# Expert-tile pipeline: earlier scatter-row computation, regrouped output-store semaphores and staging buffers around the runtime loop, and earlier reload of stored expert rows

A Trainium2 kernel in raw Bass, reviewed for correctness before it was run.

## The reference

~~~python
import numpy as np
import jax
import jax.numpy as jnp
def _softmax(x, axis=-1):
    return jax.nn.softmax(x, axis=axis)
def _gelu(x):
    return jax.nn.gelu(x, approximate=True)
def _silu(x):
    return jax.nn.silu(x)
def _sigmoid(x):
    return jax.nn.sigmoid(x)
def _layernorm(x, axis=-1, eps=1e-05):
    m = jnp.mean(x, axis=axis, keepdims=True)
    v = jnp.var(x, axis=axis, keepdims=True)
    return (x - m) / jnp.sqrt(v + eps)
def _scatter_add(tgt, idx, src, axis=0):
    return tgt.at[idx].add(src)
def _segment_sum(src, seg, n):
    return jax.ops.segment_sum(src, seg, n)
kernel_name = 'mk_adaln_d1_jaxref_r4_93bb07'
def setup_inputs(seed: int=0):
    np.random.seed(seed)
    _w = jnp.asarray
    def _L0_attn_setup():
        import jax, jax.numpy as jnp
        import numpy as np
        B, T = (4, 1024)
        D_MODEL, N_HEADS = (256, 16)
        N_SINKS, WINDOW = (4, 128)
        D_HEAD = D_MODEL // N_HEADS
        key = jax.random.key(seed)
        k1, k2, k3, k4, k5 = jax.random.split(key, 5)
        s = D_MODEL ** (-0.5)
        x = jax.random.normal(k1, (B, T, D_MODEL), dtype=jnp.float32)
        Wq = jax.random.normal(k2, (D_MODEL, D_MODEL), dtype=jnp.float32) * s
        Wk = jax.random.normal(k3, (D_MODEL, D_MODEL), dtype=jnp.float32) * s
        Wv = jax.random.normal(k4, (D_MODEL, D_MODEL), dtype=jnp.float32) * s
        Wo = jax.random.normal(k5, (D_MODEL, D_MODEL), dtype=jnp.float32) * s
        return {'x': x, 'Wq': Wq, 'Wk': Wk, 'Wv': Wv, 'Wo': Wo}
    _L0_attn_in = _L0_attn_setup()
    def _L0_ffn_setup():
        import jax, jax.numpy as jnp
        import numpy as np
        H = 256
        M = 128
        E = 16
        TOP_K = 2
        SCALE = 2.5
        NORM_TOPK = True
        B, S = (1, 256)
        def _moe(x, gate_w, w_gate, w_up, w_down, ws_gate, ws_up, ws_down):
            T = x.shape[0]
            shared = jax.nn.silu(x @ ws_gate) * (x @ ws_up) @ ws_down
            scores = jax.nn.sigmoid(x.astype(jnp.float32) @ gate_w.T.astype(jnp.float32))
            topk_w, topk_idx = jax.lax.top_k(scores, TOP_K)
            if NORM_TOPK and TOP_K > 1:
                topk_w = topk_w / (topk_w.sum(-1, keepdims=True) + 1e-20)
            topk_w = topk_w * SCALE
            route = jnp.zeros((T, E), topk_w.dtype).at[jnp.arange(T)[:, None], topk_idx].set(topk_w)
            g = jnp.einsum('th,ehm->etm', x, w_gate)
            u = jnp.einsum('th,ehm->etm', x, w_up)
            eo = jnp.einsum('etm,emh->eth', jax.nn.silu(g) * u, w_down)
            routed = jnp.einsum('te,eth->th', route.astype(x.dtype), eo)
            return routed + shared
        key = jax.random.key(seed)
        ks = jax.random.split(key, 8)
        std = 0.02
        return {'hidden_states': jax.random.normal(ks[0], (B, S, H), jnp.float32), 'gate_w': jax.random.normal(ks[1], (E, H), jnp.float32) * std, 'w_gate': jax.random.normal(ks[2], (E, H, M), jnp.float32) * std, 'w_up': jax.random.normal(ks[3], (E, H, M), jnp.float32) * std, 'w_down': jax.random.normal(ks[4], (E, M, H), jnp.float32) * std, 'ws_gate': jax.random.normal(ks[5], (H, M), jnp.float32) * std, 'ws_up': jax.random.normal(ks[6], (H, M), jnp.float32) * std, 'ws_down': jax.random.normal(ks[7], (M, H), jnp.float32) * std}
    _L0_ffn_in = _L0_ffn_setup()
    _L0_c = _w((lambda *s: np.random.randn(*s).astype(np.float32) * 0.05)(4, 256))
    _L0_wmod = _w((lambda *s: np.random.randn(*s).astype(np.float32) * 0.05)(256, 6 * 256) * 256 ** (-0.5))
    _d = {'L0_attn_x': _L0_attn_in['x'], 'L0_attn_Wq': _L0_attn_in['Wq'], 'L0_attn_Wk': _L0_attn_in['Wk'], 'L0_attn_Wv': _L0_attn_in['Wv'], 'L0_attn_Wo': _L0_attn_in['Wo'], 'L0_ffn_gate_w': _L0_ffn_in['gate_w'], 'L0_ffn_w_gate': _L0_ffn_in['w_gate'], 'L0_ffn_w_up': _L0_ffn_in['w_up'], 'L0_ffn_w_down': _L0_ffn_in['w_down'], 'L0_ffn_ws_gate': _L0_ffn_in['ws_gate'], 'L0_ffn_ws_up': _L0_ffn_in['ws_up'], 'L0_ffn_ws_down': _L0_ffn_in['ws_down'], 'L0_c': _L0_c, 'L0_wmod': _L0_wmod}
    _x0 = _d['L0_attn_x']
    _d['L0_attn_x'] = jax.random.normal(jax.random.fold_in(jax.random.key(seed), 1), (4, 1024, 256), dtype=_x0.dtype)
    del _x0
    return _d
def reference(L0_attn_x, L0_attn_Wq, L0_attn_Wk, L0_attn_Wv, L0_attn_Wo, L0_ffn_gate_w, L0_ffn_w_gate, L0_ffn_w_up, L0_ffn_w_down, L0_ffn_ws_gate, L0_ffn_ws_up, L0_ffn_ws_down, L0_c, L0_wmod):
    def _L0_attn_ref(x, Wq, Wk, Wv, Wo):
        import jax, jax.numpy as jnp
        import numpy as np
        B, T = (4, 1024)
        D_MODEL, N_HEADS = (256, 16)
        N_SINKS, WINDOW = (4, 128)
        D_HEAD = D_MODEL // N_HEADS
        b, t, d = x.shape
        def split_heads(h):
            return h.reshape(b, t, N_HEADS, D_HEAD).transpose(0, 2, 1, 3)
        q = split_heads(x @ Wq)
        k = split_heads(x @ Wk)
        v = split_heads(x @ Wv)
        sink_k, sink_v = (k[:, :, :N_SINKS], v[:, :, :N_SINKS])
        win_k = k[:, :, N_SINKS:][:, :, -WINDOW:]
        win_v = v[:, :, N_SINKS:][:, :, -WINDOW:]
        ctx_k = jnp.concatenate([sink_k, win_k], axis=2)
        ctx_v = jnp.concatenate([sink_v, win_v], axis=2)
        t_ctx = ctx_k.shape[2]
        scale = D_HEAD ** (-0.5)
        logits = jnp.einsum('bhqd,bhkd->bhqk', q, ctx_k) * scale
        rows = jnp.arange(t)[:, None]
        cols = jnp.arange(t_ctx)[None, :]
        mask = cols <= rows + (t_ctx - t)
        logits = jnp.where(mask, logits, -jnp.inf)
        w = jax.nn.softmax(logits, axis=-1)
        w = jnp.where(jnp.isnan(w), jnp.zeros_like(w), w)
        out = jnp.einsum('bhqk,bhkd->bhqd', w, ctx_v)
        out = out.transpose(0, 2, 1, 3).reshape(b, t, d)
        return out @ Wo
    def _L0_ffn_ref(hidden_states, gate_w, w_gate, w_up, w_down, ws_gate, ws_up, ws_down):
        import jax, jax.numpy as jnp
        import numpy as np
        H = 256
        M = 128
        E = 16
        TOP_K = 2
        SCALE = 2.5
        NORM_TOPK = True
        B, S = (1, 256)
        def _moe(x, gate_w, w_gate, w_up, w_down, ws_gate, ws_up, ws_down):
            T = x.shape[0]
            shared = jax.nn.silu(x @ ws_gate) * (x @ ws_up) @ ws_down
            scores = jax.nn.sigmoid(x.astype(jnp.float32) @ gate_w.T.astype(jnp.float32))
            topk_w, topk_idx = jax.lax.top_k(scores, TOP_K)
            if NORM_TOPK and TOP_K > 1:
                topk_w = topk_w / (topk_w.sum(-1, keepdims=True) + 1e-20)
            topk_w = topk_w * SCALE
            route = jnp.zeros((T, E), topk_w.dtype).at[jnp.arange(T)[:, None], topk_idx].set(topk_w)
            g = jnp.einsum('th,ehm->etm', x, w_gate)
            u = jnp.einsum('th,ehm->etm', x, w_up)
            eo = jnp.einsum('etm,emh->eth', jax.nn.silu(g) * u, w_down)
            routed = jnp.einsum('te,eth->th', route.astype(x.dtype), eo)
            return routed + shared
        b, s, h = hidden_states.shape
        x = hidden_states.reshape(-1, h)
        out = _moe(x, gate_w, w_gate, w_up, w_down, ws_gate, ws_up, ws_down)
        return out.reshape(b, s, h)
    x = L0_attn_x
    mod = (_silu(L0_c) @ L0_wmod).reshape(L0_c.shape[0], 6, 1, -1)
    sa, ca, ga, sb, cb, gb = (mod[:, 0], mod[:, 1], mod[:, 2], mod[:, 3], mod[:, 4], mod[:, 5])
    ga = (2 * (ga >= 0) - 1) * jnp.maximum(jnp.abs(ga), 0.25)
    gb = (2 * (gb >= 0) - 1) * jnp.maximum(jnp.abs(gb), 0.25)
    h = _layernorm(x, axis=-1) * (1 + ca) + sa
    x = x + ga * _L0_attn_ref(h, L0_attn_Wq, L0_attn_Wk, L0_attn_Wv, L0_attn_Wo)
    h = _layernorm(x, axis=-1) * (1 + cb) + sb
    x = x + gb * _L0_ffn_ref(h, L0_ffn_gate_w, L0_ffn_w_gate, L0_ffn_w_up, L0_ffn_w_down, L0_ffn_ws_gate, L0_ffn_ws_up, L0_ffn_ws_down)
    return x
_drawn_inputs = setup_inputs
def setup_inputs(seed=0):
    import zlib
    import numpy as np
    out = dict(_drawn_inputs(seed))
    spreads = {}
    factors = {'L0_attn_Wq': 3.3,
     'L0_attn_Wk': 3.25,
     'L0_ffn_gate_w': 8.0,
     'L0_ffn_w_gate': 8.0,
     'L0_ffn_w_up': 8.0,
     'L0_ffn_w_down': 8.0,
     'L0_ffn_ws_gate': 8.0,
     'L0_ffn_ws_up': 8.0,
     'L0_ffn_ws_down': 8.0}
    for name, (base, spread) in spreads.items():
        noise = np.random.default_rng([zlib.crc32(name.encode()), seed]).standard_normal(out[name].shape)
        drawn = base * np.exp(spread * noise) if base else spread * noise
        out[name] = jnp.asarray(drawn.astype(out[name].dtype))
    for name, factor in factors.items():
        out[name] = (out[name] * factor).astype(out[name].dtype)
    return out
~~~

## The kernel before

This version passed the check below.

Parts that the change does not touch are left out, as marked.

~~~python
from contextlib import ExitStack
import concourse.bass as bass
from concourse import mybir
ALU = mybir.AluOpType
ACT = mybir.ActivationFunctionType
AX = mybir.AxisListType
F32 = mybir.dt.float32
BF16 = mybir.dt.bfloat16
I32 = mybir.dt.int32
U32 = mybir.dt.uint32
ds = bass.ds
SP, PE = mybir.EngineType.SP, mybir.EngineType.PE
P = 128
MASKED = -1e30
EPS = 1e-5
SATURATED = 16.6355
UNROLL = 4
def bass_adaln_attention_moe(nc, x, wq, wk, wv, wo, gate_w, w_gate, w_up, w_down, ws_gate, ws_up,
                             ws_down, cond, w_mod, out):
    B, T, D = x.shape
    NE, _, M = w_gate.shape
    H, SINKS, WINDOW = 16, 4, 128
    DH = D // H
    SCALE = DH ** -0.5
    TOPK, ROUTE_SCALE = 2, 2.5
    C = D // P
    CH = H // C
    HG = H // 4
    TPB = T // P
    TILES = B * TPB
    GROUP = 4
    GPB = TPB // GROUP
    CAP = B * T // P + 1
    MAX_TILES = (B * T * TOPK - NE) // P + NE
    MAX_TILES += -MAX_TILES % UNROLL
    MIN_TILES = B * T * TOPK // P
    SURE = MIN_TILES + UNROLL
    SPARE = SURE + 2 * UNROLL - MIN_TILES
    TABLE = MAX_TILES + UNROLL
    ROWS = (NE * CAP + SPARE) * P
    NB = B * SINKS
    DA = DH + 1
    DX = D + 2
    NPAD = NE + SPARE
    HALVES = B * GPB
    SEG = HALVES * NE
    PER_HALF = GROUP * P * TOPK // P
    PART = GROUP // 2
    PARTS = HALVES + 1
    EARLY = 3 * UNROLL
    FULL_BY = 3
    EARLY_AT = HALVES - GPB
    TABLE_AT = 4
    assert ((FULL_BY + 1) * GROUP * P * TOPK - NE * (P - 1)) / P > EARLY - 1
    ROUND = 2.0 ** 23
    NR = NE + 2 * M
    assert WINDOW == P and D == 2 * P and M == P and H * SINKS == 64
    with ExitStack() as ctx:
        def sb(name, shape, dt=F32):
            return ctx.enter_context(nc.sbuf_tensor(name, shape, dt))
        def sem(name):
            return ctx.enter_context(nc.semaphore(name))
        slots = nc.dram_tensor("slots", (ROWS, DX), F32, kind="Internal").ap()
        ys = nc.dram_tensor("ys", (TOPK * B * T + NPAD * P, D), F32, kind="Internal").ap()
        mod_rows_out = nc.dram_tensor("mod_rows_out", (B, 4 * D), F32, kind="Internal").ap()
        bank = [ctx.enter_context(nc.psum_tensor(f"bank{i}", [P, 512], F32)) for i in range(8)]
# ... lines 67 to 104 left out
        GA, SB_, CB, GB = range(4)
        def normed(b, n):
            last = TPB - 2 if b == 0 else TPB - 1
            return (slice(0, 2), slice(2, last), slice(TPB - 1, TPB), slice(last, TPB - 1))[n]
        def norm_of(b, j):
            return 0 if j < 2 else 2 if j == TPB - 1 else 3 if b == 0 and j == TPB - 2 else 1
        norms = ["a0", "00", "10", "a1", "30", "01", "20", "11"]
        for b in range(1, B):
            norms += [f"a{b + 1}", f"0{b + 1}", f"2{b}", f"1{b + 1}"] if b + 1 < B else [f"2{b}"]
        def scale_no(b, j):
            return b * (TPB - 1) + j
        def norm_no(b, n):
            return norms.index(f"{n}{b}") + 1
        PT_BANK = 6, 6, 4, 6, 5
        mod_bc = sb("mod_bc", [P, B * 4 * D])
# ... lines 120 to 140 left out
        HV = 8
# ... lines 142 to 182 left out
        slot_f = sb("slot_f", [P, TOPK, GROUP])
        slot_i = sb("slot_i", [P, TOPK, TPB], I32)
        val_all = sb("val_all", [P, TOPK, TILES])
        e_neg = sb("e_neg", [P, TOPK * TILES])
# ... lines 187 to 203 left out
        full_sel = wmod_flat[:, 6 * P:6 * P + 2 * EARLY * NE].rearrange("p (n t e) -> p n t e", n=2, t=EARLY)
        full_sum = table_mem[5][:, 0:2 * EARLY].rearrange("p (n t) -> p n t", n=2)
        seg_sum = sb("seg_sum", [P, 2])
        seg_val = sb("seg_val", [P, 2])
        seg_diag = sb("seg_diag", [P, 2, P], BF16)
        n_fours = sb("n_fours", [1, 2])
        silu_first = sb("silu_first", [1, 1])
        tab = sb("tab", [1, 2 * TABLE], I32)
        misc = sb("misc", [1, NE + 1], I32)
        xt = p_flat[:, 0:UNROLL * DX].rearrange("p (k d) -> p k d", d=DX)
        first_xt = [p_flat[:, n * DX:(n + 1) * DX] for n in range(H * P // DX)]
        first_xt += [wmod_flat[:, 12 * P + n * DX:12 * P + (n + 1) * DX] for n in range(EARLY - len(first_xt))]
        def xt_tile(t):
            return first_xt[t] if t < EARLY else xt[:, t % UNROLL, :]
        def xt_loads(t):
            return max(t // UNROLL + 1, EARLY // UNROLL) * 16
        pt_flat = pt_win[:].rearrange("p h n -> p (h n)")
        y_sb = [pt_flat[:, k * D:(k + 1) * D] for k in range(UNROLL)]
        y_more = sb("y_more", [P, UNROLL, D])
        y_sb += [y_more[:, k, :] for k in range(UNROLL)]
        row_i = sb("row_i", [P, SURE + UNROLL], I32)
        PAIR = 2
        PAIRS = TILES // PAIR
        AHEAD = 2 * (HALVES - 2) - 1
        got_mem = [h_flat[:, n * 1024:(n + 1) * 1024] for n in range(2)]
        got_mem += [wmod_flat[:, n * 1024:(n + 1) * 1024] for n in range(3)] + [pt_flat[:, 1024:2048]]
        RING = len(got_mem)
        got_mem = [got_mem[p % RING] for p in range(AHEAD)]
        got_mem += [w_gu[:, n * 1024:(n + 1) * 1024] for n in range(PAIRS - AHEAD)]
        got_pair = [m.rearrange("p (t n d) -> p t n d", t=PAIR, n=TOPK) for m in got_mem]
        LAG = 2 * UNROLL
        def half_loaded(h):
            started = lambda h: (h + 1) * PER_HALF + NE
            return started(h) if h >= FULL_BY else min(started(h) + EARLY, started(FULL_BY))
        def weigh_at(t):
            d, odd = divmod(t - half_loaded(0) - LAG - 2, 2)
            return d if d >= 0 and not odd and d < TILES else None
        KEEP = half_loaded(0) + 2 * LAG + UNROLL
        def first_bank(d):
            return bank[4] if d < HEAD else bank[d % 2]
        HEAD = sum(weigh_at(t) is not None for t in range(SURE))
        names = """
        ld_cond ld_wmod ld_small ld_wqk ld_wv ld_ws ld_exp pad_dmas
        const setup_ps cond_ready mod_rows mod_ready ld_wmod_rows ld_last
        col_ready mod_out mod_first mod_in sm_gate_sb
        sm_veps sm_rs sm_xnr sm_chain sm_hr sm_kqr sm_vr sm_ps sm_sub sm_exp sm_ptr
        sm_or sm_otr sm_done
        at_ch at_xn at_xnt at_h at_q at_k at_v at_qs at_ks at_vs at_log at_sub
        at_exp at_pt at_pts at_o at_on at_ot at_ots at_out at_x
        ln_ch ln_veps ln_rstd x_centred x_scaled h_cent h_ready wsd_ready
        tr_ps tr_sb gu_ps tanh_ready act_ch act_ready aps_ready act_t_sb y_ps y_added lg_ready top_ch rt_ch masks rank_ps
        rank_read slots_ready
        early_ready cnt_ps seg_ready seg_ps tb tables waited_apart e_ready part_ready both_ready gated_ready out_ready saved
        """.split()
        S = {n: sem(n) for n in names}
        COND_T, MOD_COLS, SMALL_T, MOD_GA_SB, MOD_CB_GB, SMALL_QK, SMALL_V, SMALL_GATE = range(1, 9)
        ld_x = [sem(f"ld_x{b}") for b in range(B)]
        (xt_in, ex_tr_ps, ex_ht, ex_gu_ps, ex_silu, ex_act_sb, ex_w, ex_y_ps, ex_y_sb, row_ready,
         y_out) = [
            [sem(f"{n}{k}") for k in range(UNROLL)] for n in """
            xt_in ex_tr_ps ex_ht ex_gu_ps ex_silu ex_act_sb ex_w ex_y_ps ex_y_sb row_ready
            y_out""".split()]
        four_out = [sem(f"four_out{n}") for n in range(2)]
        OWN = SURE - UNROLL - 1
        def y_out_sem(t):
            return y_out[t % UNROLL] if t >= OWN else four_out[t // UNROLL % 2]
        OWN_FOURS = SURE // UNROLL - 1
        scattered = [sem(f"scattered{j}") for j in range(0, TPB, 2)]
        got_in = [sem(f"got_in{r}") for r in range(RING)]
        got_late = sem("got_late")
        def got_sem(p):
            if p < AHEAD:
                return got_in[p % RING], 16 * PAIR * (p // RING + 1)
            if p == AHEAD:
                return got_late, 16 * PAIR
            return ld_x[p - AHEAD - 1], 32 + 16 * PAIR
        def got(d, n):
            return got_pair[d // PAIR][:, d % PAIR, n, :]
        def xcols(t):
            return xs[:, ds(t * D, D)]
        def part_no(half, lo=0):
            return half + (half == HALVES - 1 and lo > 0)
        def mbc(b, kind, n=1):
            return mod_bc[:, ds(b * (4 * D) + kind * D, n * D)]
        class Chain:
            def __init__(self, eng, s, i=0, per=0, at=0):
                self.eng, self.s, self.i, self.per, self.n = eng, s, i, per, at
            def done(self, ins, alone=False):
                ins.then_inc(self.s, 1)
                self.n += 1
                wait = wait_apart if alone else type(self.eng).wait_ge
                wait(self.eng, self.s, self.i * self.per + self.n)
        def wait_apart(eng, s, value):
            eng.wait_ge(s, value)
            if not isinstance(value, int):
                eng.sem_inc(S["waited_apart"], 1)
        def row_col(t):
            return t if t < SURE else SURE + t % UNROLL
        def pad_rows(j):
            return pads[:, 2 * j:2 * j + DX]
        def pad_experts(eng, engine, first):
            rows = nc.values_load_multi_w_load_instructions(
                misc[0:1, first:first + NE // 2], (engine,), min_val=0, max_val=ROWS - P,
                skip_runtime_bounds_check_because="a count of at most all tokens, on its expert's first row")[1]
            for j, row in enumerate(rows):
                eng.dma_start(slots[ds(row, P), :], pad_rows(first + j)).then_inc(S["pad_dmas"], 16)
        def tile_count(eng):
            eng.wait_ge(S["tables"], 3)
            owned = eng.value_load(misc[0:1, NE:NE + 1], min_val=1, max_val=MAX_TILES // UNROLL - 1 - OWN_FOURS)
            return owned, eng.snap(owned + 1)
        def table(engine, first, n, top):
            return nc.values_load_multi_w_load_instructions(
                tab[0:1, ds(first, n)], (engine,), min_val=0, max_val=top,
                skip_runtime_bounds_check_because="the experts' numbers and tiles are clamped where the table is made")[1]
        block = ctx.enter_context(nc.Block())
        @block.sync
        def _(sp):
# ... lines 321 to 330 left out
            def load_x(b):
                tiles = TPB - 1 if b == 0 else TPB
                sp.dma_start(xs[:, b * TPB * D:(b * TPB + tiles) * D].rearrange("p (j d) -> p j d", d=D),
                             x[b, 0:tiles * P, :].rearrange("(j p) d -> p j d", p=P)).then_inc(ld_x[b], 16)
            load_x(0)
            sp.dma_start(w_route[:, :, NE:NE + M], chunks(ws_gate)).then_inc(S["ld_ws"], 16)
# ... lines 337 to 342 left out
            for b in range(B):
                sp.dma_start(mod_bc[:, b * 4 * D:(b + 1) * 4 * D], mod_rows_out[b:b + 1, :].to_broadcast([P, 4 * D]))\
                    .then_inc(S["mod_in" if b > 0 else "mod_first"], 16)
            load_x(2)
            load_x(3)
# ... lines 348 to 363 left out
            for s in range(SPARE):
                r = (NE * CAP + s) * P
                sp.dma_start(slots[r:r + P, :], pad_rows(NE + s)).then_inc(S["pad_dmas"], 16)
            def load(row, k, t=SURE):
                sp.dma_start(xt_tile(t) if t < EARLY else xt[:, k, :], slots[ds(row, P), :]).then_inc(xt_in[k], 16)
            sp.wait_ge(S["early_ready"], 1)
            sp.wait_ge(S["at_pt"], B * (HG + 1))
            for s in scattered:
                sp.wait_ge(s, 2 * 16 * TOPK * (FULL_BY + 1) // GPB)
            for t in range(EARLY):
                if t % UNROLL == 0:
                    rows = table(SP, TABLE + t, UNROLL, ROWS - P)
                load(rows[t % UNROLL], t % UNROLL, t)
            sp.wait_ge(S["tables"], 1)
            pad_experts(sp, SP, 0)
            pad_experts(sp, SP, NE // 2)
            sp.wait_ge(S["tables"], 2)
            def load_rows(d):
                p, i = divmod(d, PAIR)
                if RING <= p < AHEAD:
                    sp.wait_ge(S["out_ready"], (p - RING + 1) * PAIR)
                sp.dma_start(got_pair[p][:, i], ys[d * TOPK * P:(d + 1) * TOPK * P, :]
                             .rearrange("(p n) d -> p n d", n=TOPK)).then_inc(got_sem(p)[0], 16)
            def save(t, n):
                sp.wait_ge(S["out_ready"], t + n)
                b, j = divmod(t, TPB)
                sp.dma_start(out[b, j * P:(j + n) * P, :].rearrange("(t p) d -> p t d", p=P),
                             xs[:, t * D:(t + n) * D].rearrange("p (t d) -> p t d", d=D)).then_inc(S["saved"], 16)
            def half_done(h):
                fours = half_loaded(h) // UNROLL
                tiles = range(fours * UNROLL)
                assert len(tiles) <= OWN + 1
                for n in range(2):
                    sp.wait_ge(four_out[n], 16 * sum(y_out_sem(t) is four_out[n] for t in tiles))
                if len(tiles) > OWN:
                    sp.wait_ge(y_out[OWN % UNROLL], 16)
            loaded = kept = 0
            for t in range(EARLY, SURE):
                k, n = t % UNROLL, t // UNROLL
                if k == 0:
                    rows = table(SP, TABLE + t, UNROLL, ROWS - P)
                if t == EARLY:
                    sp.wait_ge(S["pad_dmas"], 16 * (SPARE + NE))
                    for s in scattered:
                        sp.wait_ge(s, 2 * 16 * TOPK * B)
                sp.wait_ge(row_ready[k], n if t >= EARLY + UNROLL else 1)
                load(rows[k], k)
                if weigh_at(t + 1) is not None:
                    if loaded % GROUP == 0:
                        half_done(loaded // GROUP)
                    load_rows(loaded)
                    loaded += 1
                if t >= KEEP and (t - KEEP) % 2 == 0:
                    save(kept, 1)
                    kept += 1
                if t == SURE - UNROLL:
                    last_owned, fours = tile_count(sp)
            with sp.Fori(1, fours) as owned:
                u = sp.snap(owned + OWN_FOURS)
                rows = table(SP, u * UNROLL + TABLE, UNROLL, ROWS - P)
                for k in range(UNROLL):
                    wait_apart(sp, row_ready[k], u)
                    load(rows[k], k)
            for d in range(loaded, AHEAD * PAIR):
                if d % GROUP == 0:
                    half_done(d // GROUP)
                load_rows(d)
            for t in range(kept, loaded // GROUP * GROUP):
                save(t, 1)
                kept += 1
            for k in range(UNROLL):
                wait_apart(sp, y_out[k], (fours if k < UNROLL - 1 else fours + 1) * 16)
                wait_apart(sp, xt_in[k], sp.snap(fours + OWN_FOURS) * 16)
            for d in range(AHEAD * PAIR, TILES):
                load_rows(d)
            for t in range(kept, TILES - GROUP, PAIR):
                save(t, PAIR)
            for t in range(TILES - GROUP, TILES):
                save(t, 1)
            sp.wait_ge(S["saved"], 16 * (kept + (TILES - GROUP - kept) // PAIR + GROUP))
        @block.gpsimd
        def _(pool):
            c = Chain(pool, S["const"])
            c.done(pool.memset(ident[:], 0.0))
            c.done(pool.affine_select(out=ident[:], in_=ident[:], pattern=[[-1, P]], compare_op=ALU.not_equal,
                                        fill=1.0, base=0, channel_multiplier=1))
            c.done(pool.memset(minus_half[:], -0.5))
            c.done(pool.memset(head_block[:], 1.0))
            c.done(pool.affine_select(out=head_block[:], in_=head_block[:], pattern=[[-SINKS, H]],
                                      compare_op=ALU.is_ge, fill=0.0, base=0, channel_multiplier=1))
            c.done(pool.affine_select(out=head_block[:], in_=head_block[:], pattern=[[SINKS, H]],
                                      compare_op=ALU.is_ge, fill=0.0, base=SINKS - 1, channel_multiplier=-1))
            c.done(pool.memset(own_rows[:], 1.0))
            c.done(pool.affine_select(out=own_rows[:], in_=own_rows[:], pattern=[[-DH, CH]],
# ... lines 458 to 503 left out
            c.done(pool.memset(seg_step[:, NE - 1:SEG - 1:NE], 1.0 - NE))
            assert c.n == N_CONST
            def rsqrt(b, n):
                r = normed(b, n)
# ... lines 508 to 552 left out
                if b > 0:
                    scatter(2)
                if b == 0:
                    pool.wait_ge(S["mod_in"], 16 * (B - 1))
                    scale(b + 1, 0)
                    scatter(2)
                if b + 1 < B:
                    scale(b + 1, 1)
                scatter(3)
            for part in range(HALVES - 1, PARTS):
                pool.wait_ge(S["slots_ready"], part + 1)
                for i in range(PART):
                    scatter(GROUP + (part - HALVES + 1) * PART + i)
            def put(col, y, done):
                pool.indirect_dma_start(out=ys, out_offset=bass.IndirectOffsetOnAxis(ap=row_i[:, col:col + 1], axis=0),
                                        in_=y_sb[y], in_offset=None).then_inc(done, 16)
            def add_out(d):
                pool.wait_ge(S["gated_ready"], d + 1)
                pool.tensor_tensor(xcols(d), xcols(d), got(d, 0), ALU.add).then_inc(S["out_ready"], 1)
            for t in range(SURE):
                pool.wait_ge(ex_y_sb[t % UNROLL], t // UNROLL + 1)
                put(row_col(t), t % (2 * UNROLL), y_out_sem(t))
                d = weigh_at(t - 2)
                if d is not None:
                    add_out(d)
                if t == SURE - UNROLL:
                    last_owned, fours = tile_count(pool)
            with pool.Fori(1, fours) as owned:
                u = pool.snap(owned + OWN_FOURS)
                n = pool.snap(u + 1)
                for k in range(UNROLL):
                    wait_apart(pool, row_ready[k], n)
                    wait_apart(pool, ex_y_sb[k], n)
                    put(row_col(SURE + k), k, y_out[k])
            for d in range(sum(weigh_at(t - 2) is not None for t in range(SURE)), TILES):
                add_out(d)
        @block.scalar
        def _(act):
            copy = lambda o, i: act.activation(o, i, ACT.Copy)
            for cols, s in ((slice(0, 2 * D), "ld_wmod"), (slice(2 * D, 6 * D), "ld_wmod_rows")):
                act.dma_start(wmod_sb[:, :, cols], w_mod[:, cols].rearrange("(c p) n -> p c n", p=P)).then_inc(S[s], 16)
            act.dma_start(sm_q, x[:, T - P - SINKS:T - P, :]).then_inc(S["ld_small"], 16)
            act.wait_ge(S["ld_cond"], 16)
            act.activation(cond_act[:], cond_in[:], ACT.Silu).then_inc(S["cond_ready"], 1)
            act.wait_ge(S["setup_ps"], COND_T)
            copy(cond_t[:].rearrange("p c b -> p (c b)"), bank[0][:, 0:C * B]).then_inc(S["cond_ready"], 1)
            act.wait_ge(S["const"], 3)
            act.activation(silu_first[:], minus_half[0:1, 0:1], ACT.Exp)
            for n, done in ((1, MOD_GA_SB), (2, MOD_CB_GB)):
                act.wait_ge(S["setup_ps"], done)
                copy(mod[:, n * 2 * D:(n + 1) * 2 * D], bank[4 + n][0:B, :]).then_inc(S["mod_rows"], 1)
            def small_probs():
                act.wait_ge(S["sm_ps"], 2)
                copy(sm_pt[:].rearrange("p b n -> p (b n)"), bank[2][0:H * SINKS, 0:B * NB]).then_inc(S["sm_ptr"], 1)
# ... lines 607 to 619 left out
            def at_exp(b, g):
                act.wait_ge(S["at_sub"], b * (HG + 1) + g + 1)
                if g == HG:
                    act.activation(p_sink[:], p_sink[:], ACT.Exp).then_inc(S["at_exp"], 1)
                    return
                for i in range(4):
                    h = 4 * g + i
# ... lines 627 to 629 left out
            def at_probs(b, g):
                act.wait_ge(S["at_pt"], b * (HG + 1) + g + 1)
                if g < HG:
                    copy(pt_win[:, 4 * g:4 * g + 4, :].rearrange("p h n -> p (h n)"), bank[PT_BANK[g]][:])\
                        .then_inc(S["at_pts"], 1)
                else:
                    copy(pt_sink[:], bank[PT_BANK[g]][0:H * SINKS, 0:P]).then_inc(S["at_pts"], 1)
            def centre(b, j):
# ... lines 638 to 731 left out
            def ex_h(k, n):
                act.wait_ge(ex_tr_ps[k], n)
                copy(ht[:, k, :, :].rearrange("p c n -> p (c n)"), bank[k % 2][:, 0:D]).then_inc(ex_ht[k], 1)
            def ex_y(k, n, y):
                act.wait_ge(ex_y_ps[k], n)
                copy(y_sb[y], bank[6 + k % 2][:, 0:D]).then_inc(ex_y_sb[k], 1)
            def four_stored(t):
                if t % UNROLL == 0 and t >= 2 * UNROLL:
                    act.wait_ge(four_out[t // UNROLL % 2], t // (2 * UNROLL) * UNROLL * 16)
            def ex_s(k, n):
                act.wait_ge(ex_gu_ps[k], n)
                act.activation(sg[:, k, :], bank[2 + k % 2][:, 0:P], ACT.Silu).then_inc(ex_silu[k], 1)
            def weigh(d):
                act.wait_ge(*got_sem(d // PAIR))
                if d > 0:
                    act.wait_ge(S["both_ready"], d if d < HEAD else d - 1)
                act.activation(first_bank(d)[:, 0:D], got(d, 0), ACT.Copy, scale=w_tok[:, d:d + 1])\
                    .then_inc(S["part_ready"], 1)
# ... lines 750 to 753 left out
            act.activation(silu_first[:], ones_row[0:1, 0:1], ACT.Silu)
            for t in range(SURE):
                k, n = t % UNROLL, t // UNROLL + 1
                if t < SURE - 1:
                    ex_h((k + 1) % UNROLL, n if k < UNROLL - 1 else n + 1)
                ex_s(k, n)
                if t >= 1:
                    four_stored(t - 1)
                    ex_y((t - 1) % UNROLL, (t - 1) // UNROLL + 1, (t - 1) % (2 * UNROLL))
                d = weigh_at(t)
                if d is not None:
                    weigh(d)
                if t == SURE - UNROLL:
                    last_owned, fours = tile_count(act)
            with act.Fori(1, fours) as owned:
                u = act.snap(owned + OWN_FOURS)
                n = act.snap(owned + (OWN_FOURS + 1))
                ex_h(0, n)
                for k in range(UNROLL):
                    if k < UNROLL - 1:
                        ex_h(k + 1, n)
                    ex_s(k, n)
                    wait_apart(act, y_out[(k - 1) % UNROLL], owned * 16)
                    ex_y((k - 1) % UNROLL, n if k >= 1 else u, (k - 1) % UNROLL)
            wait_apart(act, y_out[UNROLL - 1], fours * 16)
            ex_y(UNROLL - 1, act.snap(fours + OWN_FOURS), UNROLL - 1)
            for k in (UNROLL - 2, UNROLL - 1):
                wait_apart(act, ex_ht[k], act.snap(fours + OWN_FOURS))
            for d in range(HEAD, TILES):
                weigh(d)
        @block.tensor
        def _(pe):
            mm = nc.tensor.matmul
            def transpose(o, i):
                n = i.shape[0]
                return nc.tensor.transpose(o, i, ident[0:n, 0:n])
            def at_tr(b):
                pe.wait_ge(S["at_xn"], b + 1)
                for k in range(C):
                    last = transpose(bank[7][:, k * P:(k + 1) * P], at_xn_sb[:, k * P:(k + 1) * P])
                last.then_inc(S["at_xnt"], 1)
            def at_qkv(b):
                pe.wait_ge(S["at_h"], b * C + C)
                for w, c, o, s in ((wk_sb, 0, bank[5][:, 0:P], "at_k"), (wq_sb, 0, bank[4][:, 0:P], None),
                                   (wq_sb, 1, bank[4][:, P:2 * P], None), (wk_sb, 1, bank[4][:, 2 * P:3 * P], "at_q")):
# ... lines 799 to 907 left out
            def at_probs_t(b, g):
                (wait_apart if g == HG else type(pe).wait_ge)(pe, S["at_exp"], b * (HG + 1) + g + 1)
                if g in (1, 3):
                    pe.wait_ge(S["at_pts"], b * (HG + 1) + (g + 1) // 2)
                if g == HG:
                    transpose(bank[PT_BANK[g]][0:H * SINKS, 0:P], p_sink[:].rearrange("q h k -> q (h k)"))\
                        .then_inc(S["at_pt"], 1)
                    return
                for i in range(4):
                    last = transpose(bank[PT_BANK[g]][:, i * P:(i + 1) * P], p_win[:, 4 * g + i, :])
# ... lines 918 to 947 left out
            def gate_up(b, j, first=False):
                pe.wait_ge(S["tr_sb"], b * TPB + j)
                if not first or j >= 2:
                    pe.wait_ge(S["act_ready"], b * TPB + j - 1)
                    pe.wait_ge(S["lg_ready"], b * TPB + j - 1)
# ... lines 953 to 956 left out
            def act_tr(b, j, first=False):
                pe.wait_ge(S["act_ready"], b * TPB + j - 1)
                if not first or j >= 3:
                    pe.wait_ge(S["act_t_sb"], b * TPB + j - 2)
                transpose(bank[2][:, 0:P], act_sb[:, (j - 2) % UNROLL, :]).then_inc(S["aps_ready"], 1)
            def down(b, j, first=False, part=None):
                pe.wait_ge(S["act_t_sb"], b * TPB + j - 2)
                if part is not None:
                    pe.wait_ge(S["rank_read"], part + 1)
                if j == 3:
                    pe.wait_ge(S["wsd_ready"], b + 1)
                if not first or j >= 4:
                    pe.wait_ge(S["y_added"], b * TPB + j - 3)
                if j == 2:
# ... lines 971 to 1062 left out
            def ex_tr(k, n, t=None):
                pe.wait_ge(xt_in[k], n * 16 if t is None else xt_loads(t))
                x = xt[:, k, :] if t is None else xt_tile(t)
                for c in range(C):
                    last = transpose(bank[k % 2][:, c * P:(c + 1) * P], x[:, c * P:(c + 1) * P])
# ... lines 1068 to 1094 left out
            def ex_dn(k, e, n, ahead=False):
                pe.wait_ge(ex_act_sb[k], n)
                if ahead:
                    pe.wait_ge(ex_y_sb[(k - 2) % UNROLL], n if k >= 2 else n - 1)
                mm(bank[6 + k % 2][:, 0:D], act_t[:, k, :], w_dn[:, ds(e, D)], start=True, stop=True)\
                    .then_inc(ex_y_ps[k], 1)
            for t in range(SURE):
                k, n = t % UNROLL, t // UNROLL + 1
                if t < SURE - 1:
                    ex_tr((k + 1) % UNROLL, None, t + 1)
                if t == 1:
# ... lines 1106 to 1113 left out
                if t >= 1:
                    ex_dn((k - 1) % UNROLL, e[(k - 1) % UNROLL], n if k >= 1 else n - 1)
                if t == EARLY:
                    pe.wait_ge(S["tables"], 2)
                if k == 0 and t > 0:
                    e = table(PE, t, UNROLL, (NE - 1) * 2 * M)
                if t == SURE - UNROLL:
                    last_owned, fours = tile_count(pe)
            with pe.Fori(1, fours) as owned:
                u = pe.snap(owned + OWN_FOURS)
                e = table(PE, u * UNROLL - 1, UNROLL + 1, (NE - 1) * 2 * M)
                n = pe.snap(u + 1)
                ex_tr(0, n)
                ex_dn(UNROLL - 1, e[0], u, ahead=True)
                for k in range(UNROLL):
# ... lines 1129 to 1131 left out
                    if k >= 1:
                        ex_dn(k - 1, e[k], n)
            e = table(PE, last_owned * UNROLL + (OWN_FOURS * UNROLL + UNROLL - 1), 1, (NE - 1) * 2 * M)
            ex_dn(UNROLL - 1, e[0], pe.snap(fours + OWN_FOURS), ahead=True)
        @block.vector
        def _(dve):
# ... lines 1138 to 1200 left out
            def h_tile(b, j, first):
                dve.wait_ge(S["ln_rstd"], norm_no(b, norm_of(b, j)))
                if j == TPB - 1:
                    v.scalar_tensor_tensor(centred[:, 0, :], xcols(b * TPB + j), mv[:, j, 0:1], mbc(b, CB),
                                           ALU.subtract, ALU.mult).then_inc(S["h_cent"], 1)
                if not first:
                    dve.wait_ge(scattered[j // 2], b * (2 * 16 * TOPK))
                if j == TPB - 1:
                    wait_apart(dve, S["h_cent"], b + 1)
                else:
                    dve.wait_ge(S["x_scaled"], scale_no(b, j) + 1)
                v.scalar_tensor_tensor(h_sb[:, j, 0:D], scaled[:, j, :] if j < TPB - 1 else centred[:, 0, :],
                                       rstd[:, j:j + 1], mbc(b, SB_), ALU.mult, ALU.add).then_inc(S["h_ready"], 1)
            def activation(b, j):
# ... lines 1215 to 1292 left out
            def by_batch(cols):
                return cols.unsqueeze(1).unsqueeze(3).to_broadcast([P, 2, B, SINKS])
            for k in range(C):
                v.tensor_tensor(sm_h[:, k, :, :, :],
# ... lines 1297 to 1360 left out
            def early_table(step):
                if step == 0:
# ... lines 1363 to 1370 left out
                    tb.done(v.tensor_tensor(seg_k[:, 0:NE], full_end[:, 1:], full_end[:, 0:NE], ALU.subtract))
                else:
                    number = expert_no[:, 0:EARLY]
                    tb.done(v.tensor_tensor(full_sel[:, 0], full_end[:, 1:].unsqueeze(1).to_broadcast([P, EARLY, NE]),
# ... lines 1375 to 1388 left out
            def expert_table(step):
# ... lines 1390 to 1429 left out
                elif step == 5:
                    tb.done(v.tensor_scalar(n_fours[:, 0:1], seg_end[0:1, SEG - 1:], 1.0 / UNROLL, -2.5 / UNROLL - OWN_FOURS, ALU.mult,
                                            ALU.add))
                    tb.done(v.tensor_scalar(n_fours[:, 1:2], n_fours[:, 0:1], ROUND, None, ALU.add))
                    v.tensor_scalar(misc[:, NE:NE + 1], n_fours[:, 1:2], -ROUND, 1.0, ALU.add, ALU.max)\
                        .then_inc(S["tables"], 1)
            DVEE = mybir.EngineType.DVE
            def ex_weights(k, e):
                return v.tensor_copy(w_now[:, k, :, :],
                                     w_gu[:].rearrange("p (c n) -> p c n", c=C)[:, :, ds(e, 2 * M)])
            for b in range(B):
# ... lines 1441 to 1544 left out
                for n in range(TOPK):
                    tb.done(v.scalar_tensor_tensor(w_tok[:, n * TILES:(n + 1) * TILES], score[:, n, :], ROUTE_SCALE,
                                                  total[:], ALU.mult, ALU.mult))
            def ex_act(k, n):
                dve.wait_ge(ex_silu[k], n)
                v.tensor_tensor(act_t[:, k, :], bank[2 + k % 2][:, P:2 * P], sg[:, k, :], ALU.mult)\
                    .then_inc(ex_act_sb[k], 1)
            def rows(t, col, k, n):
                dve.wait_ge(ex_tr_ps[k], n)
                x = xt_tile(t) if isinstance(t, int) else xt[:, k, :]
                v.scalar_tensor_tensor(row_i[:, col:col + 1], x[:, D + 1:DX], tile_e[:, ds(t, 1)], x[:, D:D + 1],
                                       ALU.not_equal, ALU.add).then_inc(row_ready[k], 1)
            def both(d):
                dve.wait_ge(S["part_ready"], d + 1)
                v.scalar_tensor_tensor(bank[5][:, d % 2 * D:(d % 2 + 1) * D], got(d, 1), w_tok[:, d + TILES:d + TILES + 1],
                                       first_bank(d)[:, 0:D], ALU.mult, ALU.add).then_inc(S["both_ready"], 1)
            def gated(d):
                dve.wait_ge(S["both_ready"], d + 1)
                v.tensor_tensor(got(d, 0), bank[5][:, d % 2 * D:(d % 2 + 1) * D], mbc(d // TPB, GB), ALU.mult)\
                    .then_inc(S["gated_ready"], 1)
            def loop_rows(u, k, n):
                wait_apart(dve, y_out[k], (owned if k < UNROLL - 1 else owned + 1) * 16)
                rows(u * UNROLL + k, row_col(SURE + k), k, n)
            expert_table(0)
            add_y(B, 1)
            ex_weights(2, e[2])
            expert_table(1)
            add_y(B, 2)
            for t in range(SURE):
                k, n = t % UNROLL, t // UNROLL + 1
                rows(t, row_col(t), k, n)
                ex_act(k, n)
                if t == EARLY - 3:
                    dve.wait_ge(S["tables"], 2)
                if k == 1:
                    e = table(DVEE, t + 3, UNROLL, (NE - 1) * 2 * M)
                ex_weights((k + 3) % UNROLL, e[(k + 3) % UNROLL])
                if weigh_at(t) is not None:
                    both(weigh_at(t))
                if weigh_at(t - 1) is not None:
                    gated(weigh_at(t - 1))
                if t < 2:
                    expert_table(2 + t)
                if t == TABLE_AT or t == TABLE_AT + 1:
                    expert_table(4 + t - TABLE_AT)
                if t == EARLY + 2:
                    token_weights()
                if t == SURE - UNROLL:
                    last_owned, fours = tile_count(dve)
            with dve.Fori(1, fours) as owned:
                u = dve.snap(owned + OWN_FOURS)
                e = table(DVEE, u * UNROLL + 3, UNROLL, (NE - 1) * 2 * M)
                n = dve.snap(u + 1)
                for k in range(UNROLL):
                    ex_act(k, n)
                    ex_weights((k + 3) % UNROLL, e[k])
                    if k > 0:
                        loop_rows(u, k - 1, n)
                loop_rows(u, UNROLL - 1, n)
            for d in range(HEAD, TILES):
                both(d)
                gated(d)
N_CONST = 33
RT_CH = 9
RT_PAIR = 7
AFTER_COUNTED = 2
_INS = ["L0_attn_x", "L0_attn_Wq", "L0_attn_Wk", "L0_attn_Wv", "L0_attn_Wo", "L0_ffn_gate_w", "L0_ffn_w_gate",
        "L0_ffn_w_up", "L0_ffn_w_down", "L0_ffn_ws_gate", "L0_ffn_ws_up", "L0_ffn_ws_down", "L0_c", "L0_wmod"]
_OUTS = [((4, 1024, 256), "float32")]
def kernel(**inputs):
    import numpy as _np
    import concourse.bacc as _bacc
    from concourse import mybir as _mybir
    from concourse.bass_utils import run_bass_kernel_spmd as _run
    nc = _bacc.Bacc("TRN2", target_bir_lowering=False, num_devices=1)
    arrays, args = {}, []
    for name in _INS:
        a = _np.ascontiguousarray(inputs[name])
        arrays[f"in_{name}_dram"] = a
        args.append(nc.dram_tensor(f"in_{name}_dram", a.shape, _mybir.dt.from_np(a.dtype), kind="ExternalInput").ap())
    for i, (shape, dtype) in enumerate(_OUTS):
        dt = _mybir.dt.from_np(_np.dtype(dtype))
        args.append(nc.dram_tensor(f"out_{i}_dram", shape, dt, kind="ExternalOutput").ap())
    bass_adaln_attention_moe(nc, *args)
    r = _run(nc, [arrays], core_ids=[0])
    got = tuple(r.results[0][f"out_{i}_dram"] for i in range(len(_OUTS)))
    return got[0]
~~~

## The change

The change takes waits on store completion off the critical path around the runtime loop. Row indices are computed one tile ahead on VectorE, tile 67's row and store move into the loop, and loop results use a separate set of staging buffers. The last tile gets its own buffer and its own `row_i` column, so it need not wait for the preceding store. SP also starts reloading stored expert rows at every tile from `KEEP` on, which leaves fewer for the tail.

~~~diff
--- before.py
+++ after.py
@@ -220,9 +220,9 @@
         pt_flat = pt_win[:].rearrange("p h n -> p (h n)")
         y_sb = [pt_flat[:, k * D:(k + 1) * D] for k in range(UNROLL)]
         y_more = sb("y_more", [P, UNROLL, D])
         y_sb += [y_more[:, k, :] for k in range(UNROLL)]
-        row_i = sb("row_i", [P, SURE + UNROLL], I32)
+        row_i = sb("row_i", [P, SURE + UNROLL + 1], I32)
         PAIR = 2
         PAIRS = TILES // PAIR
         AHEAD = 2 * (HALVES - 2) - 1
         got_mem = [h_flat[:, n * 1024:(n + 1) * 1024] for n in range(2)]
@@ -263,11 +263,11 @@
             [sem(f"{n}{k}") for k in range(UNROLL)] for n in """
             xt_in ex_tr_ps ex_ht ex_gu_ps ex_silu ex_act_sb ex_w ex_y_ps ex_y_sb row_ready
             y_out""".split()]
         four_out = [sem(f"four_out{n}") for n in range(2)]
-        OWN = SURE - UNROLL - 1
+        OWN = SURE - 2 * UNROLL
         def y_out_sem(t):
-            return y_out[t % UNROLL] if t >= OWN else four_out[t // UNROLL % 2]
+            return y_out[t % UNROLL] if OWN <= t < OWN + UNROLL or t == SURE - 1 else four_out[t // UNROLL % 2]
         OWN_FOURS = SURE // UNROLL - 1
         scattered = [sem(f"scattered{j}") for j in range(0, TPB, 2)]
         got_in = [sem(f"got_in{r}") for r in range(RING)]
         got_late = sem("got_late")
@@ -391,13 +391,14 @@
                              xs[:, t * D:(t + n) * D].rearrange("p (t d) -> p t d", d=D)).then_inc(S["saved"], 16)
             def half_done(h):
                 fours = half_loaded(h) // UNROLL
                 tiles = range(fours * UNROLL)
-                assert len(tiles) <= OWN + 1
+                assert len(tiles) <= OWN + UNROLL
                 for n in range(2):
                     sp.wait_ge(four_out[n], 16 * sum(y_out_sem(t) is four_out[n] for t in tiles))
                 if len(tiles) > OWN:
-                    sp.wait_ge(y_out[OWN % UNROLL], 16)
+                    for k in range(UNROLL):
+                        sp.wait_ge(y_out[k], 16)
             loaded = kept = 0
             for t in range(EARLY, SURE):
                 k, n = t % UNROLL, t // UNROLL
                 if k == 0:
@@ -407,9 +408,9 @@
                     for s in scattered:
                         sp.wait_ge(s, 2 * 16 * TOPK * B)
                 sp.wait_ge(row_ready[k], n if t >= EARLY + UNROLL else 1)
                 load(rows[k], k)
-                if weigh_at(t + 1) is not None:
+                if weigh_at(t + 1) is not None or t >= KEEP:
                     if loaded % GROUP == 0:
                         half_done(loaded // GROUP)
                     load_rows(loaded)
                     loaded += 1
@@ -433,8 +434,10 @@
                 kept += 1
             for k in range(UNROLL):
                 wait_apart(sp, y_out[k], (fours if k < UNROLL - 1 else fours + 1) * 16)
                 wait_apart(sp, xt_in[k], sp.snap(fours + OWN_FOURS) * 16)
+            for n in range(2):
+                sp.wait_ge(four_out[n], 16 * sum(y_out_sem(t) is four_out[n] for t in range(SURE)))
             for d in range(AHEAD * PAIR, TILES):
                 load_rows(d)
             for t in range(kept, TILES - GROUP, PAIR):
                 save(t, PAIR)
@@ -569,10 +572,11 @@
             def add_out(d):
                 pool.wait_ge(S["gated_ready"], d + 1)
                 pool.tensor_tensor(xcols(d), xcols(d), got(d, 0), ALU.add).then_inc(S["out_ready"], 1)
             for t in range(SURE):
-                pool.wait_ge(ex_y_sb[t % UNROLL], t // UNROLL + 1)
-                put(row_col(t), t % (2 * UNROLL), y_out_sem(t))
+                if t < SURE - 1:
+                    pool.wait_ge(ex_y_sb[t % UNROLL], t // UNROLL + 1)
+                    put(row_col(t), t % (2 * UNROLL), y_out_sem(t))
                 d = weigh_at(t - 2)
                 if d is not None:
                     add_out(d)
                 if t == SURE - UNROLL:
@@ -580,11 +584,15 @@
             with pool.Fori(1, fours) as owned:
                 u = pool.snap(owned + OWN_FOURS)
                 n = pool.snap(u + 1)
                 for k in range(UNROLL):
-                    wait_apart(pool, row_ready[k], n)
-                    wait_apart(pool, ex_y_sb[k], n)
-                    put(row_col(SURE + k), k, y_out[k])
+                    before = (k - 1) % UNROLL
+                    wait_apart(pool, row_ready[before], n if k else u)
+                    wait_apart(pool, ex_y_sb[before], n if k else u)
+                    put(row_col(SURE + before), UNROLL + before, y_out[before])
+            wait_apart(pool, row_ready[UNROLL - 1], pool.snap(fours + OWN_FOURS))
+            wait_apart(pool, ex_y_sb[UNROLL - 1], pool.snap(fours + OWN_FOURS))
+            put(SURE + UNROLL, UNROLL - 1, y_out[UNROLL - 1])
             for d in range(sum(weigh_at(t - 2) is not None for t in range(SURE)), TILES):
                 add_out(d)
         @block.scalar
         def _(act):
@@ -773,10 +781,9 @@
                     if k < UNROLL - 1:
                         ex_h(k + 1, n)
                     ex_s(k, n)
                     wait_apart(act, y_out[(k - 1) % UNROLL], owned * 16)
-                    ex_y((k - 1) % UNROLL, n if k >= 1 else u, (k - 1) % UNROLL)
-            wait_apart(act, y_out[UNROLL - 1], fours * 16)
+                    ex_y((k - 1) % UNROLL, n if k >= 1 else u, UNROLL + (k - 1) % UNROLL)
             ex_y(UNROLL - 1, act.snap(fours + OWN_FOURS), UNROLL - 1)
             for k in (UNROLL - 2, UNROLL - 1):
                 wait_apart(act, ex_ht[k], act.snap(fours + OWN_FOURS))
             for d in range(HEAD, TILES):
@@ -1561,20 +1568,23 @@
             def gated(d):
                 dve.wait_ge(S["both_ready"], d + 1)
                 v.tensor_tensor(got(d, 0), bank[5][:, d % 2 * D:(d % 2 + 1) * D], mbc(d // TPB, GB), ALU.mult)\
                     .then_inc(S["gated_ready"], 1)
-            def loop_rows(u, k, n):
-                wait_apart(dve, y_out[k], (owned if k < UNROLL - 1 else owned + 1) * 16)
-                rows(u * UNROLL + k, row_col(SURE + k), k, n)
+            def loop_rows(t, k, n):
+                wait_apart(dve, y_out[k], owned * 16)
+                rows(t, row_col(SURE + k), k, n)
             expert_table(0)
             add_y(B, 1)
             ex_weights(2, e[2])
             expert_table(1)
             add_y(B, 2)
             for t in range(SURE):
                 k, n = t % UNROLL, t // UNROLL + 1
-                rows(t, row_col(t), k, n)
+                if t == 0:
+                    rows(0, row_col(0), 0, 1)
                 ex_act(k, n)
+                if t + 1 < SURE - 1:
+                    rows(t + 1, row_col(t + 1), (t + 1) % UNROLL, (t + 1) // UNROLL + 1)
                 if t == EARLY - 3:
                     dve.wait_ge(S["tables"], 2)
                 if k == 1:
                     e = table(DVEE, t + 3, UNROLL, (NE - 1) * 2 * M)
@@ -1594,14 +1604,17 @@
             with dve.Fori(1, fours) as owned:
                 u = dve.snap(owned + OWN_FOURS)
                 e = table(DVEE, u * UNROLL + 3, UNROLL, (NE - 1) * 2 * M)
                 n = dve.snap(u + 1)
+                loop_rows(u * UNROLL - 1, UNROLL - 1, u)
+                loop_rows(u * UNROLL, 0, n)
                 for k in range(UNROLL):
                     ex_act(k, n)
+                    if k < UNROLL - 2:
+                        loop_rows(u * UNROLL + (k + 1), k + 1, n)
                     ex_weights((k + 3) % UNROLL, e[k])
-                    if k > 0:
-                        loop_rows(u, k - 1, n)
-                loop_rows(u, UNROLL - 1, n)
+            rows(last_owned * UNROLL + (OWN_FOURS * UNROLL + UNROLL - 1), SURE + UNROLL, UNROLL - 1,
+                 dve.snap(fours + OWN_FOURS))
             for d in range(HEAD, TILES):
                 both(d)
                 gated(d)
 N_CONST = 33
~~~

## The check

The check is the build for the chip, then a run in the instruction-level simulator with its race detector on. The run must end, and the outputs must be finite and agree with the reference within bounds. The ways it can end:

A. it passes
B. a data race: two accesses to the same memory (SBUF, PSUM or DRAM) that nothing orders, a PSUM bank conflict among them
C. a semaphore race: a wait that different increments can meet, or an increment or clear that is not ordered with a wait and can change what the wait sees
D. deadlock or hang: instructions wait on each other for ever, whether the build finds the cycle, the simulator stops, or the run times out
E. NaN or inf turns up in an output or on the way
F. wrong values: finite, but they differ from the reference by more than the check allows
G. a read of memory that was never written or still holds another tile's data, or an access out of bounds
H. the build refuses the kernel: no space, an operand or instruction that the hardware rules do not allow, or a check of the builder such as low-precision accumulation
I. the chip stops the program with an error

## The review, before the run

Constants: `SURE`=68, `UNROLL`=4, `OWN_FOURS`=16, `EARLY`=12, `OWN`=60, `HEAD`=11, `KEEP`=56, `AHEAD`=11 pairs, `RING`=6. `owned` is clamped to at least 1 (`value_load` gives 3 as its upper bound), so the loop always runs at least once.

**Store semaphores.** Tiles 60–63 use `y_out[0..3]`, tiles 64–66 use `four_out[0]`, and tile 67 uses `y_out[3]`.
- `four_out[0]` receives 32+3 increments of 16 and `four_out[1]` receives 28. SP's new final waits ask for 560 and 448.
- `four_stored(64)` waits for 512, which is exactly fours 0, 2, …, 14. Tiles 64–66 can only be stored after that wait.
- `y_out[0..2]` receive one store before the loop and fours-1 in it, so `fours`. `y_out[3]` receives tile 63, fours-1 in the loop and one after it, so `fours + 1`. Both match SP.

**Staging buffers.** Tiles 60–63 fill `y_sb[4..7]`. In the loop, ACT rewrites `y_sb[UNROLL + (k - 1) % UNROLL]` after `y_out[(k - 1) % UNROLL] >= owned * 16`. For trip 1 that is tile 63, 60, 61, 62 in turn; on trip 2 slot 7 waits for tile 67's store. Pool uses the same index, `UNROLL + before`. The last tile uses `y_sb[3]`, last used by tile 59, whose store `four_stored(64)` covers. Dropping ACT's wait there is therefore sound.

**`row_i`.** Columns 0–66 are each used once. Columns 68–71 are rewritten only after `y_out[k] >= owned * 16`, which covers the previous store from that column. Column 72 is new and fits the width of 73. In the static part `rows(t)` still precedes `ex_act(t)` on VectorE, so `ex_y_sb` still implies the row is ready. In the loop and after it Pool waits on `row_ready` explicitly: tile 67 is the 17th increment of `row_ready[3]`, which is `u`; the last tile is `fours + OWN_FOURS`.

**Two stores on one semaphore.** The last put can be in flight together with the loop's last put on `y_out[3]`. No wait remains at the value between them; SP waits for the sum. Earlier puts on each `y_out` are separated by the wait in `loop_rows`.

**Deadlock.** `loop_rows(u*4-1)` and `loop_rows(u*4)` need stores of tiles 4u-5 and 4u-4 (63 and 60 on the first trip), which depend only on the previous trip or, on the first, on the static part. PE's `ex_tr(0, n)` needs SP's load, gated by `row_ready[0] >= u`, also from the previous trip. SP's load into slot 3 needs the row at the start of this trip. `rows(t+1)` in the static loop needs `ex_tr(t+1)`, which PE issues before the gate/up product that `ex_act(t)` already needed. No cycle.

**Earlier reloads.** SP now loads d=0..17 in its static loop.
- d=12 at t=62 waits for `out_ready >= 2`; d=16 at t=66 waits for `out_ready >= 6`, which Pool reaches at t=58. All tiles needed are already loaded.
- `half_done(5)` covers 64 tiles, within `OWN + UNROLL`.
- Saves 6–15 need only pairs 0–7, already loaded. The `saved` total is 16+6+4=26 DMAs.

This deserves the least trust: halves 3 and 4 used to be read after the loop, behind much stronger implied ordering, and now depend on `half_loaded` alone. Tiles begun by half h number at most 8(h+1)+15, so 47 and 55 against the waited 48 and 56. Early tiles are all begun by half 3. The bound holds.

**Reuse of `w_gu`.** The final `rows` follows every `ex_weights`, and the last put waits for it, so reloading over `w_gu` stays ordered.

**Tables.** Rows 1–6 now precede some `expert_table` steps. They are below `EARLY`, whose numbers should come from `early_table`; that code is not shown. Dynamic columns run from 67 to 79.

Shapes, dtypes and arithmetic are unchanged. `row_i` grows by four bytes per partition.

A 0.82, B 0.06, C 0.03, D 0.03, E 0.005, F 0.025, G 0.01, H 0.015, I 0.005.

Forecast: A

## The result

The version passed the check. It also gave the right result on a Trainium2 chip.

## Which parts matter

Each of these was run through the same check:

- the change without its part at lines 395 to 399 (from `assert len(tiles) <= OWN + 1`) of the kernel before: was refused by the build ("AssertionError:  /   line 1640, in kernel: bass_adaln_attention_moe(nc, *args) /   line 319, in bass_adaln_attention_moe: @block.sync")
- the change without its part at lines 573 to 586 (from `pool.wait_ge(ex_y_sb[t % UNROLL], t // UNROLL + 1)`) of the kernel before: read memory that it had not written, or went out of bounds ("RuntimeError: Attempt to read data for sbuf tensor row_i (id: 112) accessed memory that's uninitialized")
- the change without its part at lines 777 to 1567 (from `ex_y((k - 1) % UNROLL, n if k >= 1 else u, (k - 1) % UNROLL)`) of the kernel before: was refused by the build ("IndexError: For AP AP { tensor: Py(0x7f0ad75689a0), offset: Int(0), ap: BoxedI64Pairs([[84, 128], [1, 84]]), const_val: None, runtime_checks: RuntimeChecks(None), dep_tracking_offset: None }, index DynSlice(start=RuntimeValue(val=BinaryOp(left=RuntimeValue(val=BinaryOp(left=RuntimeValue(val=BinaryOp(left=RuntimeValue(val=BinaryOp(left=RuntimeValue(val=BinaryOp(left=RuntimeValue(val=RegisterHandles(handles=(RegisterHandle(name="DVE_DVE___fori_6922_i_snap_6925", engine=DVE),)), min_val=1, max_val=3, guaranteed_mod_val=0, out_of_modulus=1), right=RuntimeVal")

## Why

With `SURE` = 68, `OWN` = 60 and `OWN_FOURS` = 16, `owned` lies in 1..3, so every runtime loop makes `fours - 1` trips, from one to three.

**Row columns.** VectorE's static loop now stops at `if t + 1 < SURE - 1:`, so it writes columns 0 to 66. Tile 67's row goes through `loop_rows(u * UNROLL - 1, UNROLL - 1, u)`: on the first trip u = 17, so t = 67, in column 71. Pool matches this by skipping the static put at t = 67 and putting `SURE + before`.

The run that kept the old Pool code decides this. It still put `row_col(67)` = 67, a column nothing writes any more, and failed on uninitialized `row_i`. The message names the tensor, not the column; column 67 follows from the code.

**Tile index.** `loop_rows` now takes the tile number itself. In the run without that part, the old body multiplied the new argument by `UNROLL` again: (4·17 − 1)·4 + 3 = 271, against 84 columns, which is `TABLE`. The build refused it. That refusal says nothing about the ACT staging change in the same part.

**Tiles 60 to 63.** These now signal `y_out[0..3]`, and `half_done(5)`, which covers 64 tiles, waits for all four. Keeping the old assertion gave 64 <= 61 and an `AssertionError`. Raising only the bound and waiting for one `y_out`, `y_out[OWN % UNROLL]`, would have left the stores of tiles 61 to 63 without a wait of their own in `half_done(5)` (not run).

**Staging.** In the loop ACT writes `y_sb[4..7]` after `wait_apart(act, y_out[(k - 1) % UNROLL], owned * 16)`. On the first trip, 16 means that tile 63, 60, 61 or 62, the slot's last user, is stored. Each later trip asks for one more store. The last tile uses `y_sb[3]`. Its last user, tile 59, is covered by `four_stored(64)`, which waits for 512 = 32 stores on `four_out[0]`.

**Semaphore totals.** `four_out[0]` gets 32 + 3 stores and `four_out[1]` gets 28. SP's new wait for 560 asks for the stores of tiles 64 to 66 before the reloads from d = 22 on; halves 6 and 7 may need those tiles. The one for 448 repeats a wait of `half_done(5)`. `y_out[3]` receives tile 63, `fours - 1` loop stores and the last one, so `fours + 1`, as SP waits. `y_out[0..2]` receive `fours` each.

**No cycle.** In program order VectorE's row for tile 4u − 1 opens trip u, and SP's load into slot 3 of the same trip waits for it with `row_ready[3] >= u`. That row needs the store of tile 4u − 5, which Pool issues before this trip's puts, and PE's transpose of tile 4u − 1, for which `rows` waits on `ex_tr_ps[3]`.

**Earlier reloads.** SP loads d = 0..17 in its static loop. At t = 66, d = 16 asks for `out_ready >= 6`, which Pool reaches at t = 58. Halves 3 and 4 wait for 48 and 56 stored tiles.

**Not settled.** The value of `owned` in the passing run is not shown, so trips two and three may not have run. The claim that half h needs only its first `half_loaded(h)` tiles rests on how the expert table orders tiles; the pass shows it for these inputs only.

## On a chip

This version also gave the right result on a Trainium2 chip, so what stays open is other routings, for which nothing is shown. The Trainium skill's page "DMA: Bandwidth & Descriptors" warns that when two DMAs in flight share a semaphore, a wait can pass before the earlier one has landed. By the code, tiles 64 to 66 and the last two stores on `y_out[3]` do share one each, but SP's last waits on both ask for the full sum. `half_done(5)` asks for less, 512 on `four_out[0]` and 16 on `y_out[3]`, and may run while those stores are in flight; but tiles 64 to 66 are stored only after `four_stored(64)` has seen 512, and the stores on `y_out[3]` after tile 63's only after `loop_rows` has seen 16.

## The review in hindsight

The forecast A was right. What decided it was counting each store against a semaphore, a staging slot and a `row_i` column. The step "Columns 0–66 are each used once. Columns 68–71 are rewritten only after `y_out[k] >= owned * 16`" matches the run in which the old Pool code read an unwritten part of `row_i`. "`half_done(5)` covers 64 tiles, within `OWN + UNROLL`" matches the run that failed the old assertion, and "Dynamic columns run from 67 to 79" fits the 84 columns in the index error.

The review also looked at the two stores that can be in flight together on `y_out[3]`, and closed the point by stating that no wait remains at the value between them and that SP waits for the sum.

Small flaws remain. "Rows 1–6 now precede some `expert_table` steps" is loose: only rows 1, 2, 5 and 6 moved across a step, since rows 3 and 4 stood before steps 4 and 5 already. And SP's new `four_out` waits were checked for their values, 560 and 448, but the review did not say what they protect, namely the reload of rows that tiles 64 to 66 may have stored.

## What to carry to other kernels

When an iteration moves from a static loop into a runtime loop, recount for every engine which columns, slots and semaphore increments that iteration owned. One side left behind here read a `row_i` column that nothing had written.

When a helper's argument changes meaning, check every caller's range against the width of the table it indexes. When stores are regrouped over semaphores, redo each wait's total; and where two DMAs can share a semaphore in flight, check that no wait can be met by a later DMA's increments in place of an earlier one's, as the Trainium skill's DMA page warns.
